# A change to a kernel

A Trainium2 kernel in Tile for eight cores. Each change is traced through the code before it is run; then its result is given, and at the end why.

## The inputs

From the reference program:

~~~python
kernel_name = 'mk_prb_d2_jaxref_r4_605626'
~~~

The reference program's inputs, by name, type and shape, before any split over the cores:

~~~text
L0_attn_x: bfloat16 [2, 2048, 256]
L0_attn_Wq: bfloat16 [256, 256]
L0_attn_bq: bfloat16 [256]
L0_attn_Wk: bfloat16 [256, 256]
L0_attn_bk: bfloat16 [256]
L0_attn_Wv: bfloat16 [256, 256]
L0_attn_bv: bfloat16 [256]
L0_attn_Wo: bfloat16 [256, 256]
L0_attn_bo: bfloat16 [256]
L0_ffn_router_w: bfloat16 [8, 256]
L0_ffn_w1: bfloat16 [8, 256, 512]
L0_ffn_w2: bfloat16 [8, 512, 256]
L1_attn_Wq: bfloat16 [256, 256]
L1_attn_bq: bfloat16 [256]
L1_attn_Wk: bfloat16 [256, 256]
L1_attn_bk: bfloat16 [256]
L1_attn_Wv: bfloat16 [256, 256]
L1_attn_bv: bfloat16 [256]
L1_attn_Wo: bfloat16 [256, 256]
L1_attn_bo: bfloat16 [256]
L1_ffn_Wg: bfloat16 [8, 256]
L1_ffn_W1: bfloat16 [8, 512, 256]
L1_ffn_W2: bfloat16 [8, 256, 512]
L1_ffn_W3: bfloat16 [8, 512, 256]
~~~

## The kernel

This version passes the check below. Parts that the changes do not touch are left out, as marked.

~~~python
import numpy as np
import concourse.bass as bass
import concourse.tile as tile
from concourse import mybir
from concourse.libnrt import PhysicalAddress, get_dma_mask_from_physical, logical_to_physical_core_id
from concourse.kernels.custom_comms.mesh import (
    tile_mesh_allgather_device,
    tile_mesh_alltoall_device,
)
F32, F16, BF16 = mybir.dt.float32, mybir.dt.float16, mybir.dt.bfloat16
ALU, ACT, AX = mybir.AluOpType, mybir.ActivationFunctionType, mybir.AxisListType
ALL8 = ("core_a", "core_b", "hbm")
GROUPS = [list(range(8))]
NE, NT, CAP, KSEL = 8, 4, 64, 512
ROUNDS = 8
EPS = 1e-5
def input_shard_spec():
    return {
        "L0_attn_x": ("core_a", ("core_b", "hbm"), None),
        "L1_ffn_W1": (ALL8, None, None),
        "L1_ffn_W2": (ALL8, None, None),
        "L1_ffn_W3": (ALL8, None, None),
    }
def _consts():
# ... lines 25 to 32 left out
    step = np.tile(np.repeat(r, 9), (128, 1))
    c32 = np.concatenate([blk, hot, offs, doff, step], 1).astype(np.float32)
    freq = 1.0 / 10000.0 ** np.array([0.0, 2.0])
    pos = (np.arange(8)[:, None, None] % 4) * 512 + np.arange(4)[None, None, :] * 128 + p[None, :, None]
# ... lines 37 to 44 left out
def kernel(tc, ins, outs):
# ... lines 46 to 52 left out
    with ExitStack() as st:
        pool = lambda name, bufs, **k: st.enter_context(tc.tile_pool(name=name, bufs=bufs, **k))
        cst = pool("cst", 1)
        wts = pool("wts", 1)
        act = pool("act", 1)
        rot = pool("rot", 3)
        sm = pool("sm", 2)
        psA = pool("psA", 4, space=bass.MemoryType.PSUM)
        psB = pool("psB", 2, space=bass.MemoryType.PSUM)
        psC = pool("psC", 2, space=bass.MemoryType.PSUM)
        def T(p, shape, dt, name, **k):
            return p.tile(shape, dt, name=name, **k)
        def after(inst, prev):
            tc.add_manual_dep(inst.ins, prev.ins.name, mybir.DependencyInfo(mybir.DependencyClass.NoSync, mybir.DependencyReason.DATA))
            return inst
        def preload(func, prev=None):
            inst = s.preload_act_table(func)
            if prev is not None:
                after(inst, prev)
            return inst
# ... lines 73 to 84 left out
        bqkv = T(wts, [128, 768], BF16, "bqkv")
# ... lines 86 to 92 left out
        w1s = T(wts, [128, NE, 2, 512], BF16, "w1s")
# ... lines 94 to 122 left out
        onesb = T(cst, [128, 128], BF16, "onesb")
        identb = T(cst, [128, 128], BF16, "identb")
# ... lines 125 to 132 left out
        epst = T(cst, [128, 1], F32, "epst")
# ... lines 134 to 137 left out
        diag(identt, onest)
        def late_constants():
            g.memset(onesft[:], 1.0)
            diag(identft, onesft)
            diag(trit, onest, ALU.is_gt)
            g.iota(iott[:], pattern=[[1, CAP]], base=0, channel_multiplier=0, allow_small_or_imprecise_dtypes=True)
            g.tensor_copy(out=hotc[:], in_=hot9)
            g.memset(phalf[:], 0.5)
        hotc = T(cst, [128, 9], F16, "hotc")
        ident, tri, ones, iota, identf, onesf = identt[:], trit[:], onest[:], iott[:], identft[:], onesft[:]
        def ln_tiles(src, dst, mv, rstd, i0, n, on_act=()):
            for i in range(i0, i0 + n):
                stats = T(sm, [128, 6], F32, "stats")
                v.bn_stats(out=stats[:], in_=src(i))
                v.bn_aggr(out=mv[:, i, :], in_=stats[:])
            rs = rstd[:, i0 : i0 + n]
            root = s.activation(out=rs, in_=mv[:, i0 : i0 + n, 1], func=ACT.Sqrt, bias=epst[:, 0:1])
            v.reciprocal(out=rs, in_=rs)
            for i in range(i0, i0 + n):
                if i in on_act:
                    nb = T(sm, [128, 1], F32, "nb")
                    v.scalar_tensor_tensor(out=nb[:], in0=mv[:, i, 0:1], scalar=-1.0, in1=rstd[:, i : i + 1], op0=ALU.mult, op1=ALU.mult)
                    s.activation(out=dst[:, i, :], in_=src(i), func=ACT.Identity, scale=rstd[:, i : i + 1], bias=nb[:, 0:1])
                else:
                    v.tensor_scalar(out=dst[:, i, :], in0=src(i), scalar1=mv[:, i, 0:1], scalar2=rstd[:, i : i + 1], op0=ALU.subtract, op1=ALU.mult)
            return root
        def warm(n):
            pw = T(psC, [128, 4, 128], F32, "pw", tag="c")
            for _ in range(n):
                t.matmul(pw[:], lhsT=onesb[:], rhs=onesb[:].unsqueeze(1).to_broadcast([128, 4, 128]), start=True, stop=True)
        def transpose_pair(dst, src, i0, idn, dt, eng):
            pp = T(psC, [128, 2, 256], dt, "pp", tag="c")
            for ii in range(2):
                for k in range(2):
                    t.transpose(pp[:, k, ii * 128 : ii * 128 + 128], src[:, i0 + ii, k * 128 : k * 128 + 128], idn)
            return eng(dst[:, :, i0 * 128 : i0 * 128 + 256], pp[:])
        vcopy = lambda o, i: v.tensor_copy(out=o, in_=i)
        scopy = lambda o, i: s.copy(out=o, in_=i)
        wrg = T(cst, [128, 2, 16], BF16, "wrg")
        xT = T(act, [128, 2, 512], BF16, "xT", tag="xT")
        xn = T(act, [128, NT, 256], F16, "xn")
        xnT = T(act, [128, 2, 512], F16, "xnT")
        mv0 = T(act, [128, NT, 2], F32, "mv0")
        rstd0 = T(act, [128, NT], F32, "rstd0")
        qkv = T(act, [128, NT, 768], F16, "qkv")
        qT = T(act, [128, 2, 512], F16, "qT")
        mine = T(wts, [128, 3, 1024], BF16, "mine")
        share13 = T(wts, [128, 8, 2, 1024], BF16, "share13")
# ... lines 186 to 188 left out
        acc = T(act, [128, NT, 256], F32, "acc")
        bo1 = T(wts, [128, 256], F32, "bo1")
        bqk1 = T(cst, [128, 4], F32, "bqk1")
        wgrep = T(cst, [128, 2, 2, 8, 8, 2], BF16, "wgrep")
# ... lines 193 to 196 left out
        mk0 = T(act, [128, NT, 8], F16, "mk0")
        wr = T(act, [128, NT, 8], F32, "wr")
        f2 = lambda a: a.rearrange("p i e -> p (i e)")
        xg0 = T(act, [128, 2, 8, NT, CAP], F16, "xg0", tag="xg")
        ysc0 = T(act, [128, 4, NT, 256], F16, "ysc0", tag="ysc")
        def new_slots():
            P = T(act, [128, NT, 8, CAP], F16, "P")
            Pw = T(act, [128, NT, 8, CAP], F16, "Pw")
            PT = T(act, [128, NT, 4, 128], F16, "PT")
            return P, Pw, PT
        def positions(mk, windowed):
            pp = T(psC, [128, NT, 8], F32, "ppos", tag="c")
            t.matmul(f2(pp[:]), lhsT=tri, rhs=f2(mk[:]), start=True, stop=not windowed)
            if windowed:
                t.matmul(pp[:, 1::2, :], lhsT=ones, rhs=mk[:, 0::2, :], start=False, stop=True)
            pos = T(act, [128, NT, 8], F16, "pos")
            pos0 = T(sm, [128, NT, 8], F32, "pos0")
            v.tensor_scalar(out=pos0[:], in0=mk[:], scalar1=-1.0, scalar2=1024.0, op0=ALU.add, op1=ALU.mult)
            v.tensor_tensor(out=pos[:], in0=pp[:], in1=pos0[:], op=ALU.add)
            return pos
        def onehot(P, pos, i0, n, eng):
            eng.tensor_tensor(out=P[:, i0 : i0 + n], in0=iota.unsqueeze(1).unsqueeze(1).to_broadcast([128, n, 8, CAP]), in1=pos[:, i0 : i0 + n].unsqueeze(3).to_broadcast([128, n, 8, CAP]), op=ALU.is_equal)
        def weighted(Pw, P, w, i0, n, eng):
            eng.tensor_tensor(out=Pw[:, i0 : i0 + n], in0=P[:, i0 : i0 + n], in1=w[:, i0 : i0 + n].unsqueeze(3).to_broadcast([128, n, 8, CAP]), op=ALU.mult)
        def slots_t(PT, Pw, i0):
            pt_ = T(psC, [128, 2, 4, 128], F16, "ppt1", tag="c")
            for ii in range(2):
                for q in range(4):
                    t.transpose(pt_[:, ii, q, :], Pw[:, i0 + ii, 2 * q : 2 * q + 2, :].rearrange("p e c -> p (e c)"), ident)
            scopy(PT[:, i0 : i0 + 2], pt_[:])
# ... lines 227 to 239 left out
        def project0(i):
            pq = T(psA, [128, 512], F32, "pq", tag="a")
            pv = T(psC, [128, 256], F32, "pv", tag="c")
            for k in range(2):
                t.matmul(pq[:], lhsT=xnT[:, k, i * 128 : i * 128 + 128], rhs=wqkv[:, k, 0:512], start=(k == 0), stop=(k == 1))
            for k in range(2):
                t.matmul(pv[:], lhsT=xnT[:, k, i * 128 : i * 128 + 128], rhs=wqkv[:, k, 512:768], start=(k == 0), stop=(k == 1))
            v.tensor_tensor(out=qkv[:, i, 0:512], in0=pq[:], in1=bqkv[:, 0:512], op=ALU.add)
            v.tensor_tensor(out=qkv[:, i, 512:768], in0=pv[:], in1=bqkv[:, 512:768], op=ALU.add)
            rope(i)
        def router_logits():
            wsum = T(psC, [128, 8], F32, "wsum", tag="c")
            for k in range(2):
                t.matmul(wsum[:], lhsT=onesb[:], rhs=wrg[:, k, 0:8], start=(k == 0), stop=(k == 1))
            wsums = T(sm, [128, 8], F32, "wsums")
            v.tensor_copy(out=wsums[:], in_=wsum[:])
            lgp = T(psC, [128, NT, 8], F32, "lgp", tag="c")
            for i in range(NT):
                for k in range(2):
                    t.matmul(lgp[:, i, :], lhsT=xT[:, k, i * 128 : i * 128 + 128], rhs=wrg[:, k, 0:8], start=(k == 0), stop=(k == 1))
            lg = T(act, [128, NT, 8], F32, "lg")
            mws = T(sm, [128, NT, 8], F32, "mws")
            v.tensor_tensor(out=mws[:], in0=wsums[:].unsqueeze(1).to_broadcast([128, NT, 8]), in1=mv0[:, :, 0:1].to_broadcast([128, NT, 8]), op=ALU.mult)
            v.tensor_tensor(out=lg[:], in0=lgp[:], in1=mws[:], op=ALU.subtract)
            top = T(act, [128, NT, 8], F32, "top")
            for i in range(NT):
                v.max(out=top[:, i, :], in_=lg[:, i, :])
            v.tensor_tensor(out=mk0[:], in0=lg[:], in1=top[:, :, 1:2].to_broadcast([128, NT, 8]), op=ALU.is_ge)
            return lg, top
        def router_weights(lg, top):
            g.tensor_tensor(out=lg[:], in0=lg[:], in1=top[:, :, 0:1].to_broadcast([128, NT, 8]), op=ALU.subtract)
            g.tensor_tensor(out=lg[:], in0=lg[:], in1=rstd0[:].unsqueeze(2).to_broadcast([128, NT, 8]), op=ALU.mult)
            rexp = s.activation(out=lg[:], in_=lg[:], func=ACT.Exp)
            preload(ACT.Sqrt, rexp)
            g.tensor_tensor(out=lg[:], in0=lg[:], in1=mk0[:], op=ALU.mult)
            den = T(sm, [128, NT], F32, "den")
            v.reduce_sum(out=den[:], in_=lg[:], axis=AX.X)
            v.reciprocal(out=den[:], in_=den[:])
            g.tensor_scalar(out=den[:], in0=den[:], scalar1=64.0, scalar2=None, op0=ALU.mult)
            g.tensor_tensor(out=wr[:], in0=lg[:], in1=den[:].unsqueeze(2).to_broadcast([128, NT, 8]), op=ALU.mult)
        def kv_product():
            kvp = T(psC, [128, 2, 128], F32, "kvp", tag="c")
            for h in range(2):
# ... lines 283 to 289 left out
            tile_mesh_allgather_device(tc, kva[:], kvc[:].rearrange("p h j -> p (h j)"), "R p f -> S p R f", replica_groups=GROUPS)
        def own_expert(j):
            pp = T(psB, [128, 1024], BF16, "ppw", tag="b")
            if j < 2:
# ... lines 294 to 300 left out
            s.copy(out=mine[:, j, :], in_=pp[:])
        def share_up():
            tile_mesh_allgather_device(tc, share13[:].rearrange("p r j f -> p r (j f)"), mine[:, 0:2].rearrange("p j f -> p (j f)"), "R p f -> S p R f", replica_groups=GROUPS)
        def share_down():
            tile_mesh_allgather_device(tc, share2[:], mine[:, 2], "R p f -> S p R f", replica_groups=GROUPS)
        def layer1_prep():
            ptb = T(psC, [128, 6], BF16, "ptb", tag="c")
            t.transpose(ptb[:], b1r[:], identb[:6, :6])
            v.tensor_copy(out=bqk1[:], in_=ptb[:, 0:4])
            bvt = T(cst, [128, 2], BF16, "bvt")
            v.tensor_copy(out=bvt[:], in_=ptb[:, 4:6])
            pbo = T(psC, [128, 256], F32, "pbo", tag="c")
            for h in range(2):
                t.matmul(pbo[:], lhsT=bvt[:, h : h + 1].to_broadcast([128, 128]), rhs=wo[:, 1, h, :], start=(h == 0), stop=(h == 1))
            v.tensor_tensor(out=bo1[:], in0=pbo[:], in1=bo2[:, 1, :], op=ALU.add)
            sq = T(sm, [128, 2, 8], F32, "sq")
            g.tensor_tensor(out=sq[:], in0=wrg[:, :, 8:16], in1=wrg[:, :, 8:16], op=ALU.mult)
            pnw = T(psC, [128, 8], F32, "pnw", tag="c")
            for k in range(2):
                t.matmul(pnw[:], lhsT=onesf, rhs=sq[:, k, :], start=(k == 0), stop=(k == 1))
            nw8 = T(sm, [128, 8], F32, "nw8")
            nw = T(sm, [128, 1], F32, "nw")
            v.scalar_tensor_tensor(out=nw8[:], in0=pnw[:], scalar=16.2 * 16.2, in1=pc[:, 24:32], op0=ALU.mult, op1=ALU.mult, accum_out=nw[:])
            g.tensor_tensor(out=nw[:], in0=nw[:], in1=phalf[:], op=ALU.pow)
            v.tensor_scalar(out=steps[:].rearrange("p r q -> p (r q)"), in0=stepc, scalar1=nw[:, 0:1], scalar2=None, op0=ALU.mult)
            v.tensor_scalar(out=doffr[:], in0=doff, scalar1=nw[:, 0:1], scalar2=None, op0=ALU.mult)
            v.tensor_scalar(out=th[:, 0:1], in0=offs[:, 0:1], scalar1=-1.0, scalar2=nw[:, 0:1], op0=ALU.add, op1=ALU.mult)
            g.memset(wgrep[:], 0.0)
            for k in range(2):
                for hv in range(2):
                    g.tensor_copy(out=wgrep[:, k, hv, :, :, hv], in_=wrg[:, k, 8:16].unsqueeze(2).to_broadcast([128, 8, 8]))
        def kv_matrix():
            g.tensor_tensor(out=kva[:], in0=kva[:], in1=pc[:, 16:24].unsqueeze(2).to_broadcast([128, 8, 32]), op=ALU.mult)
            kvs = T(sm, [128, 2, 16], F32, "kvs")
            v.reduce_sum(out=kvs[:], in_=kva[:].rearrange("p r (h j) -> p h j r", h=2), axis=AX.X)
            kvbd = T(sm, [128, 2, 8, 16], BF16, "kvbd")
            for h in range(2):
                g.tensor_tensor(out=kvbd[:, h], in0=kvs[:, h, :].unsqueeze(1).to_broadcast([128, 8, 16]), in1=blk.unsqueeze(2).to_broadcast([128, 8, 16]), op=ALU.mult)
            pm = T(psC, [128, 2, 256], F32, "pm", tag="c")
            for h in range(2):
                t.matmul(pm[:, h, :], lhsT=kvbd[:, h].rearrange("p b j -> p (b j)"), rhs=wo[:, 0, h, :], start=True, stop=True)
            s.activation(out=mm[:], in_=pm[:], func=ACT.Copy, scale=0.25)
        def gather0(i):
            for k in range(2):
                pg = T(psA, [128, 8, CAP], F32, "pg", tag="a")
                t.matmul(pg[:].rearrange("p e c -> p (e c)"), lhsT=xn[:, i, k * 128 : k * 128 + 128], rhs=P0[:, i].rearrange("p e c -> p (e c)"), start=True, stop=True)
                (scopy if k else vcopy)(xg0[:, k, :, i, :], pg[:])
        def up0(e):
            h0 = T(rot, [128, 4, NT * CAP], F16, "h0", bufs=4)
            for m2 in range(2):
# ... lines 351 to 358 left out
            return h0
        def down0(q, hs):
            for i2 in range(2):
                py = T(psB, [128, 2, 256], F32, "py", tag="b")
                for ii in range(2):
                    i = i2 * 2 + ii
                    for m in range(4):
                        for ee in range(2):
                            last = t.matmul(py[ee * 64 : ee * 64 + 64, ii, :], lhsT=hs[ee][:, m, i * CAP : i * CAP + CAP], rhs=w2s[:, 2 * q + ee, m, :], start=(m == 0), stop=(m == 3))
                (vcopy if i2 else scopy)(ysc0[:, q, i2 * 2 : i2 * 2 + 2, :], py[:])
            return last
        with tc.manual_schedule(engines={mybir.EngineType.PE}):
            warm(3)
            for i0 in (0, 2):
                transpose_pair(xT, x, i0, identb[:], BF16, scopy)
            pt = T(psC, [128, 2, 16], BF16, "pt", tag="c")
            for k in range(2):
                t.transpose(pt[:, k, :], rw[:, k * 128 : k * 128 + 128], identb[:16, :16])
            v.tensor_copy(out=wrg[:], in_=pt[:])
            for i0 in (0, 2):
                ln_tiles(lambda i: x[:, i, :], xn, mv0, rstd0, i0, 2)
            warm(2)
            lg, top = router_logits()
            for i0 in (0, 2):
                copied = transpose_pair(xnT, xn, i0, ident, F16, scopy)
            preload(ACT.Exp, copied)
            late_constants()
            project0(0)
            pos = positions(mk0, False)
            P0, Pw0, PT0 = new_slots()
            for i in range(NT):
                onehot(P0, pos, i, 1, v)
            project0(1)
            router_weights(lg, top)
            own_expert(0)
            for i in range(NT):
                gather0(i)
            hs = [up0(0)]
            project0(2)
            hs.append(up0(1))
            project0(3)
            for i0 in (0, 2):
                weighted(Pw0, P0, wr, i0, 2, g)
            for q in range(4):
                nxt = []
                if q < 3:
                    nxt.append(up0(2 * q + 2))
                if q == 0:
                    own_expert(1)
                if q < 3:
                    nxt.append(up0(2 * q + 3))
                if q == 0:
                    kv_product()
                    share_up()
                if q == 1:
                    slots_t(PT0, Pw0, 0)
                if q == 2:
                    slots_t(PT0, Pw0, 2)
                    kv_matrix()
                if q == 3:
                    layer1_prep()
                down0(q, hs)
                hs = nxt
                if q == 0:
                    own_expert(2)
                    for i0 in (0, 2):
                        transpose_pair(qT, qkv, i0, ident, F16, scopy)
            res = []
            for i in range(NT):
                pf = T(psA, [128, 256], F32, "pf0", tag="a")
# ... lines 429 to 432 left out
                for q in range(4):
                    t.matmul(pf[:], lhsT=PT0[:, i, q, :], rhs=ysc0[:, q, i, :], start=False, stop=(q == 3))
                res.append(pf)
            warm(7)
        xn1 = T(act, [128, NT, 256], F16, "xn1")
        x1T = T(act, [128, 2, 512], F16, "x1T", tag="xT")
        mv1 = T(act, [128, NT, 2], F32, "mv1")
        rstd1 = T(act, [128, NT], F32, "rstd1")
        sct = T(act, [128, NT, 8], F32, "sct")
        scs = T(act, [128, 256], F32, "scs")
        sce = T(act, [128, 256], F32, "sce")
        q1T = T(act, [128, 2, 512], F16, "q1T")
        k1T = T(act, [128, 2, 512], F16, "k1T")
        v1 = T(act, [128, NT, 8, 33], F16, "v1")
        prob = T(wts, [128, 4, NT, 2, 64], F16, "prob", tag="w2s")
        PTp = T(wts, [128, 4, NT, 2, 64], F16, "PTp", tag="w1s")
        nmx = T(act, [128, 4, NT, 2], F32, "nmx")
        sc8 = 32.0 ** -0.5
        psl = {}
        def project(j, h, on_act):
            pq = T(psA, [128, 512], F32, "pq1", tag="a")
            for k in range(2):
                t.matmul(pq[:], lhsT=wqkv1[:, k, j * 256 + h * 128 : j * 256 + h * 128 + 128], rhs=x1T[:, k, :], start=(k == 0), stop=(k == 1))
            dst, bias = (q1T, k1T)[j], bqk1[:, j * 2 + h : j * 2 + h + 1]
            if on_act:
                s.activation(out=dst[:, h, :], in_=pq[:], func=ACT.Identity, bias=bias)
            else:
                v.tensor_scalar(out=dst[:, h, :], in0=pq[:], scalar1=bias, scalar2=None, op0=ALU.add)
        def project_v(i2):
            pv = T(psB, [128, 2, 256], F32, "pv1", tag="b")
            for ii in range(2):
                i = i2 * 2 + ii
                for k in range(2):
                    t.matmul(pv[:, ii, :], lhsT=x1T[:, k, i * 128 : i * 128 + 128], rhs=wqkv1[:, k, 512:768], start=(k == 0), stop=(k == 1))
            scopy(v1[:, i2 * 2 : i2 * 2 + 2, :, 0:32], pv[:].rearrange("p i (h d) -> p i h d", d=32))
        def scores(rg):
            ps = psl[rg] = T(psA, [128, NT, 2, 64], F32, "ps", tag="a")
            for i in range(NT):
                for hh in range(2):
                    for b in range(2):
                        tok = slice(i * 128 + b * 64, i * 128 + b * 64 + 64)
                        t.matmul(ps[b * 64 : b * 64 + 64, i, hh, :], lhsT=q1T[rg * 32 : rg * 32 + 32, hh, tok], rhs=k1T[rg * 32 : rg * 32 + 32, hh, tok], start=True, stop=True)
        def exps(rg, half):
            ps, ii = psl[rg], slice(half * 2, half * 2 + 2)
            v.tensor_reduce(out=nmx[:, rg, ii], in_=ps[:, ii], axis=AX.X, op=ALU.max)
            g.tensor_scalar(out=nmx[:, rg, ii], in0=nmx[:, rg, ii], scalar1=-sc8, scalar2=None, op0=ALU.mult)
            for i in (half * 2, half * 2 + 1):
                for hh in range(2):
                    s.activation(out=prob[:, rg, i, hh, :], in_=ps[:, i, hh, :], func=ACT.Exp, scale=sc8, bias=nmx[:, rg, i, hh : hh + 1])
        def prob_t(rg, eng):
            ppt = T(psB, [128, NT, 2, 64], F16, "ppt", tag="b")
            for i in range(NT):
                for hh in range(2):
                    for b in range(2):
                        pr = slice(b * 64, b * 64 + 64)
                        t.transpose(ppt[pr, i, hh, :], prob[pr, rg, i, hh, :], identt[pr, pr])
            eng(PTp[:, rg], ppt[:])
# ... lines 490 to 497 left out
        mm2 = T(sm, [128, 1], F32, "mm2")
        z1 = T(sm, [128, 1], F32, "z1")
        def count(rd):
            c1 = T(sm, [128, 1], F16, "c1")
            v.tensor_scalar(out=junk[:], in0=sce[:], scalar1=th[:, rd : rd + 1], scalar2=32.0, op0=ALU.is_ge, op1=ALU.add, accum_out=c1[:])
            pcnt = T(psC, [128, 9], F32, "pcnt", tag="c")
            t.matmul(pcnt[:], lhsT=c1[:].to_broadcast([128, 128]), rhs=hotc[:], start=True, stop=True)
            g.tensor_tensor(out=steps[:, rd, 8:9], in0=th[:, rd : rd + 1], in1=doffr[:, rd : rd + 1], op=ALU.add)
            return pcnt
        def narrow(rd, pcnt):
            j9 = T(sm, [128, 9], F32, "j9")
            v.scalar_tensor_tensor(out=j9[:], in0=pcnt[:], scalar=float(KSEL + 512), in1=steps[:, rd, :], op0=ALU.is_ge, op1=ALU.mult, accum_out=th[:, rd + 1 : rd + 2])
# ... lines 510 to 533 left out
        def gather(w):
            for k in range(2):
                pg = T(psA, [128, 8 * CAP], F32, "pg", tag="a")
                for i in (2 * w, 2 * w + 1):
                    t.matmul(pg[:], lhsT=xn1[:, i, k * 128 : k * 128 + 128], rhs=P[:, i].rearrange("p e c -> p (e c)"), start=(i == 2 * w), stop=(i == 2 * w + 1))
                (scopy if k else vcopy)(xg[:, w, k].rearrange("p e c -> p (e c)"), pg[:])
# ... lines 540 to 562 left out
            for q in range(4):
                t.matmul(pf[:], lhsT=PT[:, i, q, :], rhs=ysc[:, i // 2, q, :], start=(q == 0), stop=(q == 3))
            v.tensor_tensor(out=fin[:, i, :], in0=pf[:], in1=acc[:, i, :], op=ALU.add)
        with tc.manual_schedule(engines={mybir.EngineType.PE, mybir.EngineType.DVE}):
            for i in range(NT):
                root = ln_tiles(lambda i: res[i][:], xn1, mv1, rstd1, i, 1, (0, 2))
                if i % 2:
                    transpose_pair(x1T, xn1, i - 1, ident, F16, scopy if i == 1 else vcopy)
            preload(ACT.Exp, root)
            psr = T(psC, [128, 256], F32, "psr", tag="c")
            n = 0
            for hv in range(2):
                for k in range(2):
                    t.matmul(psr[:], lhsT=wgrep[:, k, hv].rearrange("p e g h -> p (e g h)"), rhs=x1T[:, k, hv * 256 : hv * 256 + 256], start=(n == 0), stop=(n == 3))
                    n += 1
            v.tensor_copy(out=scs[:], in_=psr[:])
            tile_mesh_alltoall_device(tc, sce[:], scs[:], "R (S q) t -> S (R q) t", {"q": 16}, replica_groups=GROUPS)
            share_down()
            for i in range(NT):
                v.tensor_tensor(out=acc[:, i, :], in0=res[i][:], in1=bo1[:], op=ALU.add)
            project(0, 0, True)
            project(1, 0, True)
            project(0, 1, True)
            project(1, 1, True)
            g.memset(v1[:, :, :, 32:33], 1.0)
            pst = T(psC, [128, NT, 8], F32, "pst", tag="c")
            for i in range(NT):
                for k in range(2):
                    t.matmul(pst[:, i, :], lhsT=x1T[:, k, i * 128 : i * 128 + 128], rhs=wrg[:, k, 8:16], start=(k == 0), stop=(k == 1))
            rounds = count(0)
            v.tensor_reduce(out=mm2[:], in_=sce[:], axis=AX.X, op=ALU.max)
            scores(0)
            narrow(0, rounds)
            for rd in range(1, ROUNDS):
                rounds = count(rd)
                if rd <= 3:
                    scores(rd)
                if rd == 1:
                    pmx = T(psB, [1, 128], F32, "pmx", tag="b")
                    t.transpose(pmx[:], mm2[:], identf)
                    project_v(0)
                if rd == 2:
                    scopy(sct[:], pst[:])
                    project_v(1)
                if rd == 3:
                    v.tensor_reduce(out=mx2[:], in_=pmx[:], axis=AX.X, op=ALU.max)
                if rd == 4:
                    pbc = T(psB, [128, 1], F32, "pbc", tag="b")
                    t.matmul(pbc[:], lhsT=onesf[0:1, :], rhs=mx2[:], start=True, stop=True)
                    s.activation(out=nmax[:, 0:1], in_=pbc[:], func=ACT.Copy, scale=-1.0)
                    s.activation(out=ex[:], in_=sce[:], func=ACT.Exp, bias=nmax[:, 0:1])
                exps((rd - 1) // 2, (rd - 1) % 2)
                narrow(rd, rounds)
            lo = th[:, ROUNDS : ROUNDS + 1]
            tile_mesh_allgather_device(tc, thr[:], lo, "R p f -> S p R f", replica_groups=GROUPS)
            exps(3, 1)
            v.scalar_tensor_tensor(out=junk[:], in0=sce[:], scalar=lo, in1=ex[:], op0=ALU.is_ge, op1=ALU.mult, accum_out=z1[:])
            prob_t(0, vcopy)
            pz = T(psC, [128, 1], F32, "pz", tag="c")
            t.matmul(pz[:], lhsT=onesf, rhs=z1[:], start=True, stop=True)
            v.reciprocal(out=nmax[:, 1:2], in_=pz[:])
            tile_mesh_allgather_device(tc, tl[:], nmax[:], "R p f -> S p R f", replica_groups=GROUPS)
            warm(3)
            v.tensor_tensor(out=mk[:], in0=sct[:], in1=thr[:, :, 0].unsqueeze(1).to_broadcast([128, NT, 8]), op=ALU.is_ge)
            pos = positions(mk, True)
            P, Pw, PT = new_slots()
            onehot(P, pos, 0, 1, v)
            onehot(P, pos, 1, 1, v)
            prob_t(1, vcopy)
            gather(0)
            onehot(P, pos, 2, 1, v)
            onehot(P, pos, 3, 1, v)
            bc = lambda j: tl[:, :, j].unsqueeze(1).to_broadcast([128, NT, 8])
            g.tensor_tensor(out=wt[:], in0=sct[:], in1=bc(0), op=ALU.add)
            g.tensor_scalar(out=wt[:], in0=wt[:], scalar1=0.0, scalar2=None, op0=ALU.min)
            wexp = s.activation(out=wt[:], in_=wt[:], func=ACT.Exp)
            preload(ACT.Silu, wexp)
            g.tensor_tensor(out=wt[:], in0=wt[:], in1=bc(1), op=ALU.mult)
            g.tensor_scalar(out=wt[:], in0=wt[:], scalar1=512.0, scalar2=None, op0=ALU.mult)
            for w in range(2):
                weighted(Pw, P, wt, 2 * w, 2, g)
            prob_t(2, vcopy)
            prob_t(3, vcopy)
            work = [(w, q) for w in range(2) for q in range(4)]
            h1 = pair_up(0, 0)
            gather(1)
            attn_heads(0)
            attn_heads(1)
            for n, (w, q) in enumerate(work):
                nxt = pair_up(*work[n + 1]) if n + 1 < len(work) else None
                if n == 0:
# ... lines 654 to 694 left out
~~~

## The check

Each version is built for the chip and then run in the instruction-level simulator with its race detector on. The run must end, and the outputs must be finite and agree with the reference within bounds. A version can fail by a data race, a semaphore race, a deadlock, NaN or inf, wrong values, a read of memory that it has not written, or a refusal by the build. The simulator fills memory that was never written with NaN and refuses most reads of bytes that still belong to an earlier tile. Tile gives a tile its slot at its first write; tiles of one tag take their slots in the order in which the code first writes them, while other ready work may be reordered; a deadlock over slots is found when the kernel is built.

## Change 1, to the kernel above

~~~diff
--- before.py
+++ after.py
@@ -145,22 +145,19 @@
             g.memset(phalf[:], 0.5)
         hotc = T(cst, [128, 9], F16, "hotc")
         ident, tri, ones, iota, identf, onesf = identt[:], trit[:], onest[:], iott[:], identft[:], onesft[:]
-        def ln_tiles(src, dst, mv, rstd, i0, n, on_act=()):
-            for i in range(i0, i0 + n):
-                stats = T(sm, [128, 6], F32, "stats")
-                v.bn_stats(out=stats[:], in_=src(i))
-                v.bn_aggr(out=mv[:, i, :], in_=stats[:])
-            rs = rstd[:, i0 : i0 + n]
-            root = s.activation(out=rs, in_=mv[:, i0 : i0 + n, 1], func=ACT.Sqrt, bias=epst[:, 0:1])
-            v.reciprocal(out=rs, in_=rs)
-            for i in range(i0, i0 + n):
-                if i in on_act:
-                    nb = T(sm, [128, 1], F32, "nb")
-                    v.scalar_tensor_tensor(out=nb[:], in0=mv[:, i, 0:1], scalar=-1.0, in1=rstd[:, i : i + 1], op0=ALU.mult, op1=ALU.mult)
-                    s.activation(out=dst[:, i, :], in_=src(i), func=ACT.Identity, scale=rstd[:, i : i + 1], bias=nb[:, 0:1])
-                else:
-                    v.tensor_scalar(out=dst[:, i, :], in0=src(i), scalar1=mv[:, i, 0:1], scalar2=rstd[:, i : i + 1], op0=ALU.subtract, op1=ALU.mult)
-            return root
+        def ln_stats(src, mv, rstd, i):
+            stats = T(sm, [128, 6], F32, "stats")
+            v.bn_stats(out=stats[:], in_=src)
+            v.bn_aggr(out=mv[:, i, :], in_=stats[:])
+        def ln_root(mv, rstd, i0, n):
+            return s.activation(out=rstd[:, i0 : i0 + n], in_=mv[:, i0 : i0 + n, 1], func=ACT.Sqrt, bias=epst[:, 0:1])
+        def ln_apply(src, dst, mv, rstd, i, on_act):
+            if on_act:
+                nb = T(sm, [128, 1], F32, "nb")
+                v.scalar_tensor_tensor(out=nb[:], in0=mv[:, i, 0:1], scalar=-1.0, in1=rstd[:, i : i + 1], op0=ALU.mult, op1=ALU.mult)
+                s.activation(out=dst[:, i, :], in_=src, func=ACT.Identity, scale=rstd[:, i : i + 1], bias=nb[:, 0:1])
+            else:
+                v.tensor_scalar(out=dst[:, i, :], in0=src, scalar1=mv[:, i, 0:1], scalar2=rstd[:, i : i + 1], op0=ALU.subtract, op1=ALU.mult)
         def warm(n):
             pw = T(psC, [128, 4, 128], F32, "pw", tag="c")
             for _ in range(n):
@@ -179,7 +176,7 @@
         xnT = T(act, [128, 2, 512], F16, "xnT")
         mv0 = T(act, [128, NT, 2], F32, "mv0")
         rstd0 = T(act, [128, NT], F32, "rstd0")
-        qkv = T(act, [128, NT, 768], F16, "qkv")
+        qkv = T(act, [128, NT, 768], F16, "qkv", tag="qkv")
         qT = T(act, [128, 2, 512], F16, "qT")
         mine = T(wts, [128, 3, 1024], BF16, "mine")
         share13 = T(wts, [128, 8, 2, 1024], BF16, "share13")
@@ -244,39 +241,41 @@
                 t.matmul(pq[:], lhsT=xnT[:, k, i * 128 : i * 128 + 128], rhs=wqkv[:, k, 0:512], start=(k == 0), stop=(k == 1))
             for k in range(2):
                 t.matmul(pv[:], lhsT=xnT[:, k, i * 128 : i * 128 + 128], rhs=wqkv[:, k, 512:768], start=(k == 0), stop=(k == 1))
-            v.tensor_tensor(out=qkv[:, i, 0:512], in0=pq[:], in1=bqkv[:, 0:512], op=ALU.add)
-            v.tensor_tensor(out=qkv[:, i, 512:768], in0=pv[:], in1=bqkv[:, 512:768], op=ALU.add)
-            rope(i)
+            def finish():
+                v.tensor_tensor(out=qkv[:, i, 0:512], in0=pq[:], in1=bqkv[:, 0:512], op=ALU.add)
+                v.tensor_tensor(out=qkv[:, i, 512:768], in0=pv[:], in1=bqkv[:, 512:768], op=ALU.add)
+                rope(i)
+            return finish
         def router_logits():
-            wsum = T(psC, [128, 8], F32, "wsum", tag="c")
-            for k in range(2):
-                t.matmul(wsum[:], lhsT=onesb[:], rhs=wrg[:, k, 0:8], start=(k == 0), stop=(k == 1))
-            wsums = T(sm, [128, 8], F32, "wsums")
-            v.tensor_copy(out=wsums[:], in_=wsum[:])
-            lgp = T(psC, [128, NT, 8], F32, "lgp", tag="c")
+            lgp = T(psC, [128, NT + 1, 8], F32, "lgp", tag="c")
+            for k in range(2):
+                t.matmul(lgp[:, NT, :], lhsT=onesb[:], rhs=wrg[:, k, 0:8], start=(k == 0), stop=(k == 1))
             for i in range(NT):
                 for k in range(2):
                     t.matmul(lgp[:, i, :], lhsT=xT[:, k, i * 128 : i * 128 + 128], rhs=wrg[:, k, 0:8], start=(k == 0), stop=(k == 1))
             lg = T(act, [128, NT, 8], F32, "lg")
+            top = T(act, [128, NT, 8], F32, "top")
+            wsums = T(sm, [128, 8], F32, "wsums")
             mws = T(sm, [128, NT, 8], F32, "mws")
+            v.tensor_copy(out=wsums[:], in_=lgp[:, NT, :])
             v.tensor_tensor(out=mws[:], in0=wsums[:].unsqueeze(1).to_broadcast([128, NT, 8]), in1=mv0[:, :, 0:1].to_broadcast([128, NT, 8]), op=ALU.mult)
-            v.tensor_tensor(out=lg[:], in0=lgp[:], in1=mws[:], op=ALU.subtract)
-            top = T(act, [128, NT, 8], F32, "top")
+            v.tensor_tensor(out=lg[:], in0=lgp[:, 0:NT, :], in1=mws[:], op=ALU.subtract)
             for i in range(NT):
                 v.max(out=top[:, i, :], in_=lg[:, i, :])
             v.tensor_tensor(out=mk0[:], in0=lg[:], in1=top[:, :, 1:2].to_broadcast([128, NT, 8]), op=ALU.is_ge)
             return lg, top
-        def router_weights(lg, top):
+        def router_exp(lg, top):
             g.tensor_tensor(out=lg[:], in0=lg[:], in1=top[:, :, 0:1].to_broadcast([128, NT, 8]), op=ALU.subtract)
             g.tensor_tensor(out=lg[:], in0=lg[:], in1=rstd0[:].unsqueeze(2).to_broadcast([128, NT, 8]), op=ALU.mult)
             rexp = s.activation(out=lg[:], in_=lg[:], func=ACT.Exp)
             preload(ACT.Sqrt, rexp)
-            g.tensor_tensor(out=lg[:], in0=lg[:], in1=mk0[:], op=ALU.mult)
+        def router_weights(lg):
+            v.tensor_tensor(out=lg[:], in0=lg[:], in1=mk0[:], op=ALU.mult)
             den = T(sm, [128, NT], F32, "den")
             v.reduce_sum(out=den[:], in_=lg[:], axis=AX.X)
             v.reciprocal(out=den[:], in_=den[:])
-            g.tensor_scalar(out=den[:], in0=den[:], scalar1=64.0, scalar2=None, op0=ALU.mult)
-            g.tensor_tensor(out=wr[:], in0=lg[:], in1=den[:].unsqueeze(2).to_broadcast([128, NT, 8]), op=ALU.mult)
+            v.tensor_scalar(out=den[:], in0=den[:], scalar1=64.0, scalar2=None, op0=ALU.mult)
+            v.tensor_tensor(out=wr[:], in0=lg[:], in1=den[:].unsqueeze(2).to_broadcast([128, NT, 8]), op=ALU.mult)
         def kv_product():
             kvp = T(psC, [128, 2, 128], F32, "kvp", tag="c")
             for h in range(2):
@@ -303,39 +302,42 @@
             tile_mesh_allgather_device(tc, share13[:].rearrange("p r j f -> p r (j f)"), mine[:, 0:2].rearrange("p j f -> p (j f)"), "R p f -> S p R f", replica_groups=GROUPS)
         def share_down():
             tile_mesh_allgather_device(tc, share2[:], mine[:, 2], "R p f -> S p R f", replica_groups=GROUPS)
-        def layer1_prep():
+        bvt = T(cst, [128, 2], BF16, "bvt")
+        sq = T(sm, [128, 2, 8], F32, "sq")
+        nw = T(sm, [128, 1], F32, "nw")
+        def layer1_biases():
             ptb = T(psC, [128, 6], BF16, "ptb", tag="c")
             t.transpose(ptb[:], b1r[:], identb[:6, :6])
             v.tensor_copy(out=bqk1[:], in_=ptb[:, 0:4])
-            bvt = T(cst, [128, 2], BF16, "bvt")
             v.tensor_copy(out=bvt[:], in_=ptb[:, 4:6])
+            g.tensor_tensor(out=sq[:], in0=wrg[:, :, 8:16], in1=wrg[:, :, 8:16], op=ALU.mult)
+            g.memset(wgrep[:], 0.0)
+            for k in range(2):
+                for hv in range(2):
+                    g.tensor_copy(out=wgrep[:, k, hv, :, :, hv], in_=wrg[:, k, 8:16].unsqueeze(2).to_broadcast([128, 8, 8]))
+        def layer1_prep():
             pbo = T(psC, [128, 256], F32, "pbo", tag="c")
             for h in range(2):
                 t.matmul(pbo[:], lhsT=bvt[:, h : h + 1].to_broadcast([128, 128]), rhs=wo[:, 1, h, :], start=(h == 0), stop=(h == 1))
             v.tensor_tensor(out=bo1[:], in0=pbo[:], in1=bo2[:, 1, :], op=ALU.add)
-            sq = T(sm, [128, 2, 8], F32, "sq")
-            g.tensor_tensor(out=sq[:], in0=wrg[:, :, 8:16], in1=wrg[:, :, 8:16], op=ALU.mult)
             pnw = T(psC, [128, 8], F32, "pnw", tag="c")
             for k in range(2):
                 t.matmul(pnw[:], lhsT=onesf, rhs=sq[:, k, :], start=(k == 0), stop=(k == 1))
             nw8 = T(sm, [128, 8], F32, "nw8")
-            nw = T(sm, [128, 1], F32, "nw")
             v.scalar_tensor_tensor(out=nw8[:], in0=pnw[:], scalar=16.2 * 16.2, in1=pc[:, 24:32], op0=ALU.mult, op1=ALU.mult, accum_out=nw[:])
             g.tensor_tensor(out=nw[:], in0=nw[:], in1=phalf[:], op=ALU.pow)
+        def search_grid():
             v.tensor_scalar(out=steps[:].rearrange("p r q -> p (r q)"), in0=stepc, scalar1=nw[:, 0:1], scalar2=None, op0=ALU.mult)
             v.tensor_scalar(out=doffr[:], in0=doff, scalar1=nw[:, 0:1], scalar2=None, op0=ALU.mult)
             v.tensor_scalar(out=th[:, 0:1], in0=offs[:, 0:1], scalar1=-1.0, scalar2=nw[:, 0:1], op0=ALU.add, op1=ALU.mult)
-            g.memset(wgrep[:], 0.0)
-            for k in range(2):
-                for hv in range(2):
-                    g.tensor_copy(out=wgrep[:, k, hv, :, :, hv], in_=wrg[:, k, 8:16].unsqueeze(2).to_broadcast([128, 8, 8]))
+        kvbd = T(sm, [128, 2, 8, 16], BF16, "kvbd")
         def kv_matrix():
             g.tensor_tensor(out=kva[:], in0=kva[:], in1=pc[:, 16:24].unsqueeze(2).to_broadcast([128, 8, 32]), op=ALU.mult)
             kvs = T(sm, [128, 2, 16], F32, "kvs")
             v.reduce_sum(out=kvs[:], in_=kva[:].rearrange("p r (h j) -> p h j r", h=2), axis=AX.X)
-            kvbd = T(sm, [128, 2, 8, 16], BF16, "kvbd")
             for h in range(2):
                 g.tensor_tensor(out=kvbd[:, h], in0=kvs[:, h, :].unsqueeze(1).to_broadcast([128, 8, 16]), in1=blk.unsqueeze(2).to_broadcast([128, 8, 16]), op=ALU.mult)
+        def kv_out():
             pm = T(psC, [128, 2, 256], F32, "pm", tag="c")
             for h in range(2):
                 t.matmul(pm[:, h, :], lhsT=kvbd[:, h].rearrange("p b j -> p (b j)"), rhs=wo[:, 0, h, :], start=True, stop=True)
@@ -344,7 +346,7 @@
             for k in range(2):
                 pg = T(psA, [128, 8, CAP], F32, "pg", tag="a")
                 t.matmul(pg[:].rearrange("p e c -> p (e c)"), lhsT=xn[:, i, k * 128 : k * 128 + 128], rhs=P0[:, i].rearrange("p e c -> p (e c)"), start=True, stop=True)
-                (scopy if k else vcopy)(xg0[:, k, :, i, :], pg[:])
+                (vcopy if (k, i) in ((0, 2), (0, 3)) else scopy)(xg0[:, k, :, i, :], pg[:])
         def up0(e):
             h0 = T(rot, [128, 4, NT * CAP], F16, "h0", bufs=4)
             for m2 in range(2):
@@ -367,62 +369,81 @@
                             last = t.matmul(py[ee * 64 : ee * 64 + 64, ii, :], lhsT=hs[ee][:, m, i * CAP : i * CAP + CAP], rhs=w2s[:, 2 * q + ee, m, :], start=(m == 0), stop=(m == 3))
                 (vcopy if i2 else scopy)(ysc0[:, q, i2 * 2 : i2 * 2 + 2, :], py[:])
             return last
-        with tc.manual_schedule(engines={mybir.EngineType.PE}):
-            warm(3)
-            for i0 in (0, 2):
-                transpose_pair(xT, x, i0, identb[:], BF16, scopy)
-            pt = T(psC, [128, 2, 16], BF16, "pt", tag="c")
+        ordered = {mybir.EngineType.PE, mybir.EngineType.DVE, mybir.EngineType.Activation}
+        with tc.manual_schedule(engines=ordered):
+            warm(2)
+            late_constants()
+            for i in (0, 1):
+                ln_stats(x[:, i, :], mv0, rstd0, i)
+            transpose_pair(xT, x, 0, identb[:], BF16, scopy)
+            ln_root(mv0, rstd0, 0, 2)
+            transpose_pair(xT, x, 2, identb[:], BF16, scopy)
+            for i in (2, 3):
+                ln_stats(x[:, i, :], mv0, rstd0, i)
+            ln_root(mv0, rstd0, 2, 2)
+            pt = T(psB, [128, 2, 16], BF16, "pt", tag="b")
             for k in range(2):
                 t.transpose(pt[:, k, :], rw[:, k * 128 : k * 128 + 128], identb[:16, :16])
             v.tensor_copy(out=wrg[:], in_=pt[:])
-            for i0 in (0, 2):
-                ln_tiles(lambda i: x[:, i, :], xn, mv0, rstd0, i0, 2)
-            warm(2)
+            v.reciprocal(out=rstd0[:, 0:2], in_=rstd0[:, 0:2])
+            for i in (0, 1):
+                ln_apply(x[:, i, :], xn, mv0, rstd0, i, False)
+            warm(1)
             lg, top = router_logits()
+            v.reciprocal(out=rstd0[:, 2:4], in_=rstd0[:, 2:4])
+            pos = positions(mk0, False)
+            for i in (2, 3):
+                ln_apply(x[:, i, :], xn, mv0, rstd0, i, False)
+            P0, Pw0, PT0 = new_slots()
             for i0 in (0, 2):
                 copied = transpose_pair(xnT, xn, i0, ident, F16, scopy)
             preload(ACT.Exp, copied)
-            late_constants()
-            project0(0)
-            pos = positions(mk0, False)
-            P0, Pw0, PT0 = new_slots()
-            for i in range(NT):
-                onehot(P0, pos, i, 1, v)
-            project0(1)
-            router_weights(lg, top)
+            warm(1)
+            onehot(P0, pos, 0, 1, v)
+            for i in range(NT):
+                if i + 1 < NT:
+                    onehot(P0, pos, i + 1, 1, v)
+                gather0(i)
             own_expert(0)
-            for i in range(NT):
-                gather0(i)
             hs = [up0(0)]
-            project0(2)
+            fp = project0(0)
+            router_exp(lg, top)
+            fp()
             hs.append(up0(1))
-            project0(3)
+            fp = project0(1)
+            fp()
+            fp = project0(2)
+            fp()
+            router_weights(lg)
             for i0 in (0, 2):
                 weighted(Pw0, P0, wr, i0, 2, g)
-            for q in range(4):
-                nxt = []
-                if q < 3:
-                    nxt.append(up0(2 * q + 2))
-                if q == 0:
-                    own_expert(1)
-                if q < 3:
-                    nxt.append(up0(2 * q + 3))
-                if q == 0:
-                    kv_product()
-                    share_up()
-                if q == 1:
-                    slots_t(PT0, Pw0, 0)
-                if q == 2:
-                    slots_t(PT0, Pw0, 2)
-                    kv_matrix()
-                if q == 3:
-                    layer1_prep()
-                down0(q, hs)
-                hs = nxt
-                if q == 0:
-                    own_expert(2)
-                    for i0 in (0, 2):
-                        transpose_pair(qT, qkv, i0, ident, F16, scopy)
+            nxt = [up0(2)]
+            fp = project0(3)
+            fp()
+            own_expert(1)
+            down0(0, hs)
+            nxt.append(up0(3))
+            hs = nxt
+            kv_product()
+            share_up()
+            layer1_biases()
+            nxt = [up0(4)]
+            own_expert(2)
+            slots_t(PT0, Pw0, 0)
+            down0(1, hs)
+            nxt.append(up0(5))
+            hs = nxt
+            for i0 in (0, 2):
+                transpose_pair(qT, qkv, i0, ident, F16, scopy)
+            layer1_prep()
+            kv_matrix()
+            nxt = [up0(6)]
+            slots_t(PT0, Pw0, 2)
+            down0(2, hs)
+            kv_out()
+            search_grid()
+            nxt.append(up0(7))
+            down0(3, nxt)
             res = []
             for i in range(NT):
                 pf = T(psA, [128, 256], F32, "pf0", tag="a")
@@ -433,7 +454,7 @@
                 for q in range(4):
                     t.matmul(pf[:], lhsT=PT0[:, i, q, :], rhs=ysc0[:, q, i, :], start=False, stop=(q == 3))
                 res.append(pf)
-            warm(7)
+            warm(5)
         xn1 = T(act, [128, NT, 256], F16, "xn1")
         x1T = T(act, [128, 2, 512], F16, "x1T", tag="xT")
         mv1 = T(act, [128, NT, 2], F32, "mv1")
@@ -445,7 +466,7 @@
         k1T = T(act, [128, 2, 512], F16, "k1T")
         v1 = T(act, [128, NT, 8, 33], F16, "v1")
         prob = T(wts, [128, 4, NT, 2, 64], F16, "prob", tag="w2s")
-        PTp = T(wts, [128, 4, NT, 2, 64], F16, "PTp", tag="w1s")
+        PTp = T(act, [128, 4, NT, 2, 64], F16, "PTp", tag="qkv")
         nmx = T(act, [128, 4, NT, 2], F32, "nmx")
         sc8 = 32.0 ** -0.5
         psl = {}
@@ -472,13 +493,13 @@
                     for b in range(2):
                         tok = slice(i * 128 + b * 64, i * 128 + b * 64 + 64)
                         t.matmul(ps[b * 64 : b * 64 + 64, i, hh, :], lhsT=q1T[rg * 32 : rg * 32 + 32, hh, tok], rhs=k1T[rg * 32 : rg * 32 + 32, hh, tok], start=True, stop=True)
-        def exps(rg, half):
-            ps, ii = psl[rg], slice(half * 2, half * 2 + 2)
-            v.tensor_reduce(out=nmx[:, rg, ii], in_=ps[:, ii], axis=AX.X, op=ALU.max)
-            g.tensor_scalar(out=nmx[:, rg, ii], in0=nmx[:, rg, ii], scalar1=-sc8, scalar2=None, op0=ALU.mult)
-            for i in (half * 2, half * 2 + 1):
+        def row_max(rg):
+            v.tensor_reduce(out=nmx[:, rg], in_=psl[rg][:], axis=AX.X, op=ALU.max)
+            g.tensor_scalar(out=nmx[:, rg], in0=nmx[:, rg], scalar1=-sc8, scalar2=None, op0=ALU.mult)
+        def exps(rg):
+            for i in range(NT):
                 for hh in range(2):
-                    s.activation(out=prob[:, rg, i, hh, :], in_=ps[:, i, hh, :], func=ACT.Exp, scale=sc8, bias=nmx[:, rg, i, hh : hh + 1])
+                    s.activation(out=prob[:, rg, i, hh, :], in_=psl[rg][:, i, hh, :], func=ACT.Exp, scale=sc8, bias=nmx[:, rg, i, hh : hh + 1])
         def prob_t(rg, eng):
             ppt = T(psB, [128, NT, 2, 64], F16, "ppt", tag="b")
             for i in range(NT):
@@ -563,75 +584,100 @@
             for q in range(4):
                 t.matmul(pf[:], lhsT=PT[:, i, q, :], rhs=ysc[:, i // 2, q, :], start=(q == 0), stop=(q == 3))
             v.tensor_tensor(out=fin[:, i, :], in0=pf[:], in1=acc[:, i, :], op=ALU.add)
-        with tc.manual_schedule(engines={mybir.EngineType.PE, mybir.EngineType.DVE}):
-            for i in range(NT):
-                root = ln_tiles(lambda i: res[i][:], xn1, mv1, rstd1, i, 1, (0, 2))
-                if i % 2:
-                    transpose_pair(x1T, xn1, i - 1, ident, F16, scopy if i == 1 else vcopy)
+        with tc.manual_schedule(engines=ordered):
+            def normalize(i, on_act):
+                v.reciprocal(out=rstd1[:, i : i + 1], in_=rstd1[:, i : i + 1])
+                ln_apply(res[i][:], xn1, mv1, rstd1, i, on_act)
+            def residual(i):
+                v.tensor_tensor(out=acc[:, i, :], in0=res[i][:], in1=bo1[:], op=ALU.add)
+            psr = T(psC, [128, 256], F32, "psr", tag="c")
+            def gate(hv):
+                for k in range(2):
+                    t.matmul(psr[:], lhsT=wgrep[:, k, hv].rearrange("p e g h -> p (e g h)"), rhs=x1T[:, k, hv * 256 : hv * 256 + 256], start=(hv + k == 0), stop=(hv + k == 2))
+            for i in range(NT):
+                ln_stats(res[i][:], mv1, rstd1, i)
+                root = ln_root(mv1, rstd1, i, 1)
+                if i:
+                    normalize(i - 1, i != 2)
+                if i == 2:
+                    transpose_pair(x1T, xn1, 0, ident, F16, scopy)
+                    gate(0)
+                    residual(0)
+            normalize(3, False)
+            transpose_pair(x1T, xn1, 2, ident, F16, vcopy)
             preload(ACT.Exp, root)
-            psr = T(psC, [128, 256], F32, "psr", tag="c")
-            n = 0
-            for hv in range(2):
-                for k in range(2):
-                    t.matmul(psr[:], lhsT=wgrep[:, k, hv].rearrange("p e g h -> p (e g h)"), rhs=x1T[:, k, hv * 256 : hv * 256 + 256], start=(n == 0), stop=(n == 3))
-                    n += 1
+            gate(1)
             v.tensor_copy(out=scs[:], in_=psr[:])
             tile_mesh_alltoall_device(tc, sce[:], scs[:], "R (S q) t -> S (R q) t", {"q": 16}, replica_groups=GROUPS)
             share_down()
-            for i in range(NT):
-                v.tensor_tensor(out=acc[:, i, :], in0=res[i][:], in1=bo1[:], op=ALU.add)
+            for i in (1, 2, 3):
+                residual(i)
             project(0, 0, True)
             project(1, 0, True)
+            g.memset(v1[:, :, :, 32:33], 1.0)
+            rounds = count(0)
+            v.tensor_reduce(out=mm2[:], in_=sce[:], axis=AX.X, op=ALU.max)
             project(0, 1, True)
-            project(1, 1, True)
-            g.memset(v1[:, :, :, 32:33], 1.0)
+            project(1, 1, False)
             pst = T(psC, [128, NT, 8], F32, "pst", tag="c")
             for i in range(NT):
                 for k in range(2):
                     t.matmul(pst[:, i, :], lhsT=x1T[:, k, i * 128 : i * 128 + 128], rhs=wrg[:, k, 8:16], start=(k == 0), stop=(k == 1))
-            rounds = count(0)
-            v.tensor_reduce(out=mm2[:], in_=sce[:], axis=AX.X, op=ALU.max)
-            scores(0)
+            scopy(sct[:], pst[:])
             narrow(0, rounds)
             for rd in range(1, ROUNDS):
                 rounds = count(rd)
-                if rd <= 3:
-                    scores(rd)
                 if rd == 1:
+                    scores(0)
                     pmx = T(psB, [1, 128], F32, "pmx", tag="b")
                     t.transpose(pmx[:], mm2[:], identf)
+                    scores(1)
+                if rd == 2:
+                    scores(2)
+                    row_max(0)
+                    scores(3)
+                    exps(0)
+                if rd == 3:
+                    row_max(1)
                     project_v(0)
-                if rd == 2:
-                    scopy(sct[:], pst[:])
-                    project_v(1)
-                if rd == 3:
+                    exps(1)
                     v.tensor_reduce(out=mx2[:], in_=pmx[:], axis=AX.X, op=ALU.max)
                 if rd == 4:
+                    project_v(1)
+                    row_max(2)
                     pbc = T(psB, [128, 1], F32, "pbc", tag="b")
                     t.matmul(pbc[:], lhsT=onesf[0:1, :], rhs=mx2[:], start=True, stop=True)
                     s.activation(out=nmax[:, 0:1], in_=pbc[:], func=ACT.Copy, scale=-1.0)
                     s.activation(out=ex[:], in_=sce[:], func=ACT.Exp, bias=nmax[:, 0:1])
-                exps((rd - 1) // 2, (rd - 1) % 2)
+                    exps(2)
+                if rd == 5:
+                    row_max(3)
+                    exps(3)
+                    warm(1)
+                if rd == 6:
+                    prob_t(0, vcopy)
+                    warm(1)
+                if rd == 7:
+                    prob_t(1, vcopy)
+                    warm(1)
                 narrow(rd, rounds)
             lo = th[:, ROUNDS : ROUNDS + 1]
             tile_mesh_allgather_device(tc, thr[:], lo, "R p f -> S p R f", replica_groups=GROUPS)
-            exps(3, 1)
             v.scalar_tensor_tensor(out=junk[:], in0=sce[:], scalar=lo, in1=ex[:], op0=ALU.is_ge, op1=ALU.mult, accum_out=z1[:])
-            prob_t(0, vcopy)
+            prob_t(2, vcopy)
             pz = T(psC, [128, 1], F32, "pz", tag="c")
             t.matmul(pz[:], lhsT=onesf, rhs=z1[:], start=True, stop=True)
             v.reciprocal(out=nmax[:, 1:2], in_=pz[:])
             tile_mesh_allgather_device(tc, tl[:], nmax[:], "R p f -> S p R f", replica_groups=GROUPS)
-            warm(3)
+            prob_t(3, vcopy)
+            attn_heads(0)
             v.tensor_tensor(out=mk[:], in0=sct[:], in1=thr[:, :, 0].unsqueeze(1).to_broadcast([128, NT, 8]), op=ALU.is_ge)
             pos = positions(mk, True)
             P, Pw, PT = new_slots()
             onehot(P, pos, 0, 1, v)
             onehot(P, pos, 1, 1, v)
-            prob_t(1, vcopy)
+            attn_heads(1)
             gather(0)
-            onehot(P, pos, 2, 1, v)
-            onehot(P, pos, 3, 1, v)
             bc = lambda j: tl[:, :, j].unsqueeze(1).to_broadcast([128, NT, 8])
             g.tensor_tensor(out=wt[:], in0=sct[:], in1=bc(0), op=ALU.add)
             g.tensor_scalar(out=wt[:], in0=wt[:], scalar1=0.0, scalar2=None, op0=ALU.min)
@@ -639,15 +685,13 @@
             preload(ACT.Silu, wexp)
             g.tensor_tensor(out=wt[:], in0=wt[:], in1=bc(1), op=ALU.mult)
             g.tensor_scalar(out=wt[:], in0=wt[:], scalar1=512.0, scalar2=None, op0=ALU.mult)
+            onehot(P, pos, 2, 1, v)
+            onehot(P, pos, 3, 1, v)
             for w in range(2):
                 weighted(Pw, P, wt, 2 * w, 2, g)
-            prob_t(2, vcopy)
-            prob_t(3, vcopy)
             work = [(w, q) for w in range(2) for q in range(4)]
             h1 = pair_up(0, 0)
             gather(1)
-            attn_heads(0)
-            attn_heads(1)
             for n, (w, q) in enumerate(work):
                 nxt = pair_up(*work[n + 1]) if n + 1 < len(work) else None
                 if n == 0:
~~~

### Trace

1. The diff in order, no judgement.
- `ln_tiles` becomes `ln_stats`, `ln_root`, `ln_apply` (tiles `stats`, `nb`, `mv`, `rstd`).
- `qkv` gets tag "qkv"; later `PTp` moves from `wts`/"w1s" to `act`/"qkv".
- `project0` returns `finish`.
- `router_logits` merges `wsum` into `lgp[:, NT, :]`; the router weights split in two and the second part moves to `v`.
- `layer1_prep` splits in three (`bvt`, `sq`, `nw` hoisted); `kv_matrix` splits off `kv_out` (`kvbd` hoisted).
- `gather0` copies change engine.
- Layer 0 is reordered, with Activation also in program order; `pt` moves to psB.
- `exps` splits into `row_max` and `exps`.
- Layer 1 is reordered: `gate` with `psr` open across it, `scores` paired, `prob_t` and `attn_heads` earlier.

2. Layernorm, layer 0. Writers: `bn_aggr` to `mv0[:, i, :]`, then Sqrt to `rstd0[:, 0:2]` and `rstd0[:, 2:4]`, then `v.reciprocal` in place on each half. `ln_apply` 0 and 1 follow the first reciprocal, 2 and 3 the second. Does `router_exp` meet a half that is not inverted? It is traced after both reciprocals. `mws` reads all four means in `mv0`, and all four `ln_stats` precede `router_logits`. Closed.

3. `late_constants` now comes right after `warm(2)`. Its Pool writes to `trit`, `iott`, `identft`, `onesft`, `hotc` and `phalf` are traced before `positions`, `onehot` and `layer1_prep` read them. `hotc` is bound after the `def` but before the call. Closed.

4. `lgp` is `[128, 5, 8]` F32, 160 bytes of one bank. Five groups run one after another: column block 4 with start at k=0, then blocks 0 to 3. Can the `start=True` of block 0 spoil block 4? The Trainium skill's PSUM page says `first_mm` clears the bits of the bank but not the data, and block 4 has already had its k=1 matmul. No group is open when the next starts. `wsums` is copied to SBUF before `mws`; the subtraction then has one PSUM input, `lgp[:, 0:NT, :]`, and one SBUF input. Legal.

5. `project0(i)`: `finish` captures the argument `i` and this call's `pq` and `pv`. Only `router_exp`, which takes no PSUM, lies between `project0(0)` and its `fp()`. All four `fp()` calls precede `kv_product` and the `qT` transposes. No part of `qkv` is read unwritten by those callers' order.

6. `gather0`: onehot 0 first, then in the loop onehot 1, gather 0; onehot 2, gather 1; onehot 3, gather 2; gather 3. Each gather reads its own `P0[:, i]`, already written. The eight copies cover both k and every i of `xg0`; DVE takes (0,2) and (0,3), ACT the rest. `up0(0)` comes afterwards. Closed.

7. `h0` has 4 slots. Up 0, 1, 2; down of (0,1); up 3; up 4; down of (2,3); up 5; up 6; down of (4,5); up 7; down of (6,7). `hs` at q=1 is [2,3], at q=2 [4,5], and q=3 gets `nxt` = [6,7]. At most four are live, and each fifth first write comes after the readers of the slot it needs. No cycle.

8. Engines in program order can deadlock where a tile's first write needs a slot whose last access is traced later. For psC (2 slots) in layer 0: `pw`, `pp`, `lgp`, `ppos`, `pv`, `kvp`, `ptb`, `pbo`, `pnw`, `pm`. In the printed parts each is read before two later first writes of the tag. psB: `pt` is copied to `wrg` at once, and `py` is evacuated per i2. psA: the `pg` copies are immediate, and the four `pf0` tiles fill the tag.

9. Layer 1 preparation. `sq` and `wgrep` are written in `layer1_biases`, before `layer1_prep` and `gate`. `bvt` is written before `pbo`. `nw` gets its accumulator, then the Pool power, then `search_grid` reads it. `search_grid` precedes `count(0)`, so `steps`, `doffr` and `th[:, 0:1]` exist. `kvbd` is written in `kv_matrix` and read in `kv_out`, and `mm` is written before the `res` groups. The order `kv_product` then `share_up` then alltoall is kept, and every core enters the collectives in the same order.

10. Layer 1 loop by hand. i=0: stats, root. i=1: stats, root, `normalize(0, True)`. i=2: `normalize(1, False)`, transposes of 0 and 1, `gate(0)`, `residual(0)`. i=3: `normalize(2, True)`; then `normalize(3, False)`. Every `xn1` slice is written before its transpose. `psr`: (0,0) start, (0,1) and (1,0) neither, (1,1) has hv+k=2, stop. Does the transpose between the gates clear its bits? `pp` holds the other psC slot, hence another bank, and `first_mm` clears only its own bank. The sum survives.

11. `res` slots. `project(0, 0)` takes psA's fifth tile; it waits for `res[0]`, whose readers are `ln_stats`, `normalize(0)` and `residual(0)`, all earlier. The remaining residuals also precede `project`. DVE and ACT both read one `res` bank, but Tile orders two engines on a bank. Closed.

12. Rounds. psC: `pcnt` of round 0 and `pst` are live together; `pst` is drained by `scopy(sct[:], pst[:])` before `count(1)`, and `narrow(0)` frees the other. In rounds 5 to 7 `warm(1)` takes the second slot beside `pcnt` and has no reader. psA: `ps` 0 to 3 occupy four slots by round 2; `exps` ends in round 5, before `gather`. psB: `pmx` from round 1 stays until round 3 while `pv1` uses the other slot; round 4 starts with both usable. Then `pbc` and the `ppt` tiles are drained promptly.

13. `row_max(rg)` reduces `[128,4,2,64]` to `nmx[:, rg]`, `[128,4,2]`; Pool scales in SBUF; `exps` reads the bias afterwards, every (i, hh). Rounds: max 0 and exp 0 in 2, 1 in 3, 2 in 4, 3 in 5. `prob_t` 0, 1 in rounds 6, 7; 2 and 3 after the loop. Each `prob[:, rg]` is complete. Consecutive `scores` use different row tiles; the skill warns about different row tiles writing one bank, but each `rg` has its own PSUM tile.

14. `PTp` under "qkv": 4096 bytes in a slot of 6144, no growth. Its first write is in round 6; the printed `qkv` readers, and the `kv_product` and rope calls, are in layer 0. Does anything read `qkv` after? No printed line does. `attn_heads(0)` comes after `prob_t(3)`, both `project_v` and the memset of `v1`. Its body is left out, so its PSUM tags cannot be checked.

15. The tail: `onehot` 0 and 1 precede `gather(0)`, 2 and 3 precede `weighted` and `gather(1)`. `thr` and `tl` are read after their allgathers. `sct` is written in round 0's stretch. Closed.

16. Weighing: no printed place yields a fault. The riskiest new access is `psr` held open across another transpose, closed by the separate psC slot and by `start=(hv + k == 0)`; next is `PTp` over `qkv`, closed by the layer-0 readers. The remaining risk sits in the omitted `attn_heads` slots and the in-order ACT queue. The forecast is a pass.

Verdict before the run: it passes the check (chance of passing: 82 in 100).

### Result

The version passed the check.

## Why change 1 passed

A near version read memory that it had not written, or went out of bounds:

~~~text
concourse.bass_interp.WorkerFailure: Worker process crashed during simulation: 3 (exit code 1), 4 (exit code 1), 5 (exit code 1), 6 (exit code 1), 7 (exit code 1), 8 (exit code 1)
Worker 3 raised RuntimeError: Attempt to read data for sbuf tensor P_1299 (id: 171) accessed memory that's potentially conflicting with
- P_298 (line 64, id: 69)
(The other workers' errors are in this exception's `raised`, and on stderr.)
~~~

From that version to this one:

~~~diff
--- before.py
+++ after.py
@@ -686,8 +686,8 @@
             g.tensor_tensor(out=wt[:], in0=wt[:], in1=bc(1), op=ALU.mult)
             g.tensor_scalar(out=wt[:], in0=wt[:], scalar1=512.0, scalar2=None, op0=ALU.mult)
+            onehot(P, pos, 2, 1, v)
+            onehot(P, pos, 3, 1, v)
             for w in range(2):
                 weighted(Pw, P, wt, 2 * w, 2, g)
-            onehot(P, pos, 2, 1, v)
-            onehot(P, pos, 3, 1, v)
             work = [(w, q) for w in range(2) for q in range(4)]
             h1 = pair_up(0, 0)
~~~

It could most easily have broken at the layer-1 one-hot tile. `new_slots()` is called twice, and both `P` tiles fall in `act`, whose `bufs` is 1, under the default tag "P". The second `P` therefore takes the bytes of layer 0's `P`, and it gets the slot at its first write, `onehot(P, pos, 0, 1, v)`.

Each `onehot` writes one token tile, `P[:, i0 : i0 + n]`. `weighted(Pw, P, wt, 2 * w, 2, g)` reads two: w=0 reads tiles 0 and 1, w=1 reads tiles 2 and 3. In this version `onehot(P, pos, 2, 1, v)` and `onehot(P, pos, 3, 1, v)` stand before the `for w in range(2)` loop, so all four quarters are written under the new `P` before `weighted` reads them; `gather(0)`, which comes earlier, reads only tiles 0 and 1.

The near version differs only in tracing those two calls after the loop. Its read at w=1 met bytes that nobody had yet written as the new tile. The message names exactly this: a read of `P_1299` conflicting with `P_298`, an earlier tile named `P`. Tile orders accesses as the code traces them, so a writer traced after the reader cannot supply its data. The deciding rule, that most reads of bytes still belonging to an earlier tile are refused, comes from the check's description and the message.

On a chip. No chip run of this version is shown, and a pass in the simulator leaves that open.

The trace in hindsight. Step 15 decided it: "2 and 3 precede `weighted` and `gather(1)`". It closes the right read, without naming the slot shared with layer 0's `P`; step 16 ranks `psr` and `PTp` as riskier instead.

In step 8, "the four `pf0` tiles fill the tag" stands, as `psA` has 4 buffers. Its psC list is false in two places: it leaves out the `ppt1` tile of `slots_t`, and "each is read" does not hold for `pw`, which has no reader (step 12 says so itself). Neither slip hides a fault: `ppt1` is copied out by `scopy` inside `slots_t`, and the last access of `pw` is its own matmul inside `warm`. Step 5's "Only `router_exp`, which takes no PSUM, lies between `project0(0)` and its `fp()`" recounts correctly and stands.

Steps 7, 8, 9 and 14 lean on left-out bodies (`up0`, `own_expert`, `kv_product`, `rope`, `attn_heads`). The pass settles, for the simulator, the doubts about `attn_heads` slots and the in-order ACT queue.

To carry over. When a reordering moves partial writes of a tile that reuses an earlier tile's slot, check for each reader that every slice it reads is written, under the new tile, earlier in the code.
